# DLRM tower: block-diagonal alpha preparation on 128 partitions, a re-laid early arena, and transposes moved to the head of each group

A Trainium2 kernel in raw Bass, reviewed for correctness before it was run.

## The reference

~~~python
import numpy as np
import jax
import jax.numpy as jnp
def _softmax(x, axis=-1):
    return jax.nn.softmax(x, axis=axis)
def _gelu(x):
    return jax.nn.gelu(x, approximate=True)
def _silu(x):
    return jax.nn.silu(x)
def _sigmoid(x):
    return jax.nn.sigmoid(x)
def _layernorm(x, axis=-1, eps=1e-05):
    m = jnp.mean(x, axis=axis, keepdims=True)
    v = jnp.var(x, axis=axis, keepdims=True)
    return (x - m) / jnp.sqrt(v + eps)
def _scatter_add(tgt, idx, src, axis=0):
    return tgt.at[idx].add(src)
def _segment_sum(src, seg, n):
    return jax.ops.segment_sum(src, seg, n)
kernel_name = 'mk_dlrm_tower_d1_rec_r8_0c36bf'
def setup_inputs(seed: int=0):
    np.random.seed(seed)
    _w = jnp.asarray
    def _rec_inputs():
        import jax
        import jax.numpy as jnp
        _tk = jax.random.key(seed)
        dense_ctx = jax.random.normal(jax.random.fold_in(_tk, 190), (2048, 16), jnp.float32)
        ids = jnp.stack([jax.random.randint(jax.random.fold_in(_tk, 200 + f), (2048,), 0, v, jnp.int32) for f, v in enumerate([12500, 1250, 1000, 1250, 12500, 125000, 125000, 125000, 1250, 1000, 12500, 1000, 1250, 12500, 1250, 1250])], axis=1)
        tbl_0 = 0.05 * jax.random.normal(jax.random.fold_in(_tk, 500 + 0), (12500, 16), jnp.float32)
        tbl_1 = 0.05 * jax.random.normal(jax.random.fold_in(_tk, 500 + 1), (1250, 16), jnp.float32)
        tbl_2 = 0.05 * jax.random.normal(jax.random.fold_in(_tk, 500 + 2), (1000, 16), jnp.float32)
        tbl_3 = 0.05 * jax.random.normal(jax.random.fold_in(_tk, 500 + 3), (1250, 16), jnp.float32)
        tbl_4 = 0.05 * jax.random.normal(jax.random.fold_in(_tk, 500 + 4), (12500, 16), jnp.float32)
        tbl_5 = 0.05 * jax.random.normal(jax.random.fold_in(_tk, 500 + 5), (125000, 16), jnp.float32)
        tbl_6 = 0.05 * jax.random.normal(jax.random.fold_in(_tk, 500 + 6), (125000, 16), jnp.float32)
        tbl_7 = 0.05 * jax.random.normal(jax.random.fold_in(_tk, 500 + 7), (125000, 16), jnp.float32)
        tbl_8 = 0.05 * jax.random.normal(jax.random.fold_in(_tk, 500 + 8), (1250, 16), jnp.float32)
        tbl_9 = 0.05 * jax.random.normal(jax.random.fold_in(_tk, 500 + 9), (1000, 16), jnp.float32)
        tbl_10 = 0.05 * jax.random.normal(jax.random.fold_in(_tk, 500 + 10), (12500, 16), jnp.float32)
        tbl_11 = 0.05 * jax.random.normal(jax.random.fold_in(_tk, 500 + 11), (1000, 16), jnp.float32)
        tbl_12 = 0.05 * jax.random.normal(jax.random.fold_in(_tk, 500 + 12), (1250, 16), jnp.float32)
        tbl_13 = 0.05 * jax.random.normal(jax.random.fold_in(_tk, 500 + 13), (12500, 16), jnp.float32)
        tbl_14 = 0.05 * jax.random.normal(jax.random.fold_in(_tk, 500 + 14), (1250, 16), jnp.float32)
        tbl_15 = 0.05 * jax.random.normal(jax.random.fold_in(_tk, 500 + 15), (1250, 16), jnp.float32)
        _rk = jax.random.fold_in(_tk, 7)
        r_x0 = -0.000233584 + 0.999828 * jax.random.normal(jax.random.fold_in(_rk, 101), (2048, 39, 16), jnp.float32)
        W_top1 = 0.0606339 * jax.random.normal(jax.random.fold_in(_tk, 801), (272, 512), jnp.float32)
        W_top2 = 0.0441942 * jax.random.normal(jax.random.fold_in(_tk, 802), (512, 256), jnp.float32)
        W_top3 = 0.0625 * jax.random.normal(jax.random.fold_in(_tk, 803), (256, 1), jnp.float32)
        b_top1 = jnp.zeros((512,), jnp.float32)
        b_top2 = jnp.zeros((256,), jnp.float32)
        return (dense_ctx, ids, tbl_0, tbl_1, tbl_2, tbl_3, tbl_4, tbl_5, tbl_6, tbl_7, tbl_8, tbl_9, tbl_10, tbl_11, tbl_12, tbl_13, tbl_14, tbl_15, r_x0, W_top1, b_top1, W_top2, b_top2, W_top3)
    dense_ctx, ids, tbl_0, tbl_1, tbl_2, tbl_3, tbl_4, tbl_5, tbl_6, tbl_7, tbl_8, tbl_9, tbl_10, tbl_11, tbl_12, tbl_13, tbl_14, tbl_15, r_x0, W_top1, b_top1, W_top2, b_top2, W_top3 = _rec_inputs()
    def _L0_rec_setup():
        import jax, jax.numpy as jnp
        import numpy as np
        B, S, F, D, K = (1024, 16, 39, 16, 16)
        key = jax.random.key(seed)
        k1, k2, k3, k4, k5 = jax.random.split(key, 5)
        xl = jax.random.normal(k1, (B, S, D), dtype=jnp.float32)
        x0 = jax.random.normal(k2, (B, F, D), dtype=jnp.float32)
        w = jnp.broadcast_to(jnp.eye(D, dtype=jnp.float32), (K, D, D)) + 0.02 * jax.random.normal(k3, (K, D, D), dtype=jnp.float32)
        alpha = jnp.ones((S * F, K), dtype=jnp.float32) + 0.02 * jax.random.normal(k4, (S * F, K), dtype=jnp.float32)
        hv = jnp.ones((K, D, 1), dtype=jnp.float32) + 0.02 * jax.random.normal(k5, (K, D, 1), dtype=jnp.float32)
        return {'xl': xl, 'x0': x0, 'w': w, 'alpha': alpha, 'hv': hv}
    _L0_rec_all = _L0_rec_setup()
    _L0_rec_in = {k: v for k, v in _L0_rec_all.items() if k in ('w', 'alpha', 'hv')}
    del _L0_rec_all
    return {'dense_ctx': dense_ctx, 'ids': ids, 'tbl_0': tbl_0, 'tbl_1': tbl_1, 'tbl_2': tbl_2, 'tbl_3': tbl_3, 'tbl_4': tbl_4, 'tbl_5': tbl_5, 'tbl_6': tbl_6, 'tbl_7': tbl_7, 'tbl_8': tbl_8, 'tbl_9': tbl_9, 'tbl_10': tbl_10, 'tbl_11': tbl_11, 'tbl_12': tbl_12, 'tbl_13': tbl_13, 'tbl_14': tbl_14, 'tbl_15': tbl_15, 'r_x0': r_x0, 'W_top1': W_top1, 'b_top1': b_top1, 'W_top2': W_top2, 'b_top2': b_top2, 'W_top3': W_top3, 'L0_rec_w': _L0_rec_in['w'], 'L0_rec_alpha': _L0_rec_in['alpha'], 'L0_rec_hv': _L0_rec_in['hv']}
def reference(dense_ctx, ids, tbl_0, tbl_1, tbl_2, tbl_3, tbl_4, tbl_5, tbl_6, tbl_7, tbl_8, tbl_9, tbl_10, tbl_11, tbl_12, tbl_13, tbl_14, tbl_15, r_x0, W_top1, b_top1, W_top2, b_top2, W_top3, L0_rec_w, L0_rec_alpha, L0_rec_hv):
    import jax
    import jax.numpy as jnp
    def _L0_rec_ref(xl, x0, w, alpha, hv):
        import jax, jax.numpy as jnp
        import numpy as np
        B, S, F, D, K = (1024, 16, 39, 16, 16)
        b, s, d = xl.shape
        f = x0.shape[1]
        A = jnp.repeat(x0, s, axis=1)
        Bm = jnp.repeat(xl, f, axis=2).reshape(b, s * f, d)
        out = jnp.einsum('bnh,bnd,nk,khd,kd->bkh', A, Bm, alpha, w, hv[..., 0])
        return out
    e = jnp.stack([tbl_0[ids[:, 0]], tbl_1[ids[:, 1]], tbl_2[ids[:, 2]], tbl_3[ids[:, 3]], tbl_4[ids[:, 4]], tbl_5[ids[:, 5]], tbl_6[ids[:, 6]], tbl_7[ids[:, 7]], tbl_8[ids[:, 8]], tbl_9[ids[:, 9]], tbl_10[ids[:, 10]], tbl_11[ids[:, 11]], tbl_12[ids[:, 12]], tbl_13[ids[:, 13]], tbl_14[ids[:, 14]], tbl_15[ids[:, 15]]], axis=1)
    z = _L0_rec_ref(e, r_x0, L0_rec_w, L0_rec_alpha, L0_rec_hv)
    z = z.reshape(z.shape[0], -1)
    h = jnp.concatenate([z, dense_ctx], axis=1)
    h = jnp.maximum(h @ W_top1 + b_top1, 0.0)
    h = jnp.maximum(h @ W_top2 + b_top2, 0.0)
    y = h @ W_top3
    return y
_drawn_inputs = setup_inputs
def setup_inputs(seed=0):
    import zlib
    import numpy as np
    out = dict(_drawn_inputs(seed))
    spreads = {'b_top1': (0.0, 0.1), 'b_top2': (0.0, 0.1)}
    factors = {}
    for name, (base, spread) in spreads.items():
        noise = np.random.default_rng([zlib.crc32(name.encode()), seed]).standard_normal(out[name].shape)
        drawn = base * np.exp(spread * noise) if base else spread * noise
        out[name] = jnp.asarray(drawn.astype(out[name].dtype))
    for name, factor in factors.items():
        out[name] = (out[name] * factor).astype(out[name].dtype)
    return out
~~~

## The kernel before

This version passed the check below.

~~~python
from contextlib import ExitStack
import numpy as np
import concourse.bass as bass
from concourse import mybir
F32 = mybir.dt.float32
F16 = mybir.dt.float16
BF16 = mybir.dt.bfloat16
I32 = mybir.dt.int32
ALU = mybir.AluOpType
ACT = mybir.ActivationFunctionType
AX_X = mybir.AxisListType.X
P = 128
VOCAB = [12500, 1250, 1000, 1250, 12500, 125000, 125000, 125000, 1250, 1000, 12500, 1000, 1250, 12500, 1250, 1250]
B, F, H, D, K = 2048, 39, 16, 16, 16
S = len(VOCAB)
E = S * D
REP = F
BLOCK = S * D
J = 8
ONE_HOT = [2, 9, 11, 1, 3, 8, 12, 14]
GATHERED = [s for s in range(S) if s not in ONE_HOT]
RC = 125
CHUNKS = [VOCAB[s] // RC for s in ONE_HOT]
CHUNK0 = [sum(CHUNKS[:n]) for n in range(len(ONE_HOT))]
NCHUNK = sum(CHUNKS)
PARTS = 3
TILES = B // P
GB = 256
TPG = GB // P
SLOTS = 3
GROUPS = B // GB
HP = H // 2
FM = 32
MC = J // 2
NC = MC + 1
EXW = MC * P + P
XLP = (NC + 1) // 2
N1, N2 = 512, 256
DC = 16
def first_value(f):
    return BLOCK * f // REP
def spread_runs():
    runs = []
    for lo, hi in ((0, FM), (FM, F)):
        for odd in (0, 1):
            fs = list(range(lo + odd, hi, 2))
            while fs:
                n = 1
                while n < len(fs) and first_value(fs[n]) == first_value(fs[0]) + 13 * n:
                    n += 1
                n -= n > 1 and first_value(fs[n - 1]) + J > E
                width = min(J, E - first_value(fs[0]))
                runs.append((fs[0], n, first_value(fs[0]), width))
                fs = fs[n:]
    return runs
RUNS = spread_runs()
def shape_constants():
    e = np.arange(F * BLOCK).reshape(F, D, D)
    first = np.array([first_value(f) for f in range(F)])[:, None, None, None]
    slot = (e[:, :, None, :] // REP) == first + np.arange(J)[None, None, :, None]
    slot_mask = slot.transpose(1, 0, 2, 3).reshape(D, F * P).astype(np.float32)
    slot_block = (np.arange(P)[:, None] // D == np.arange(J)[None]).astype(np.float32)
    rows = np.arange(P)
    half = np.stack([rows // FM % 2 == 0, rows // FM % 2 == 1, rows // 64 == 0, rows // 64 == 1], 1)
    table_row = np.concatenate([np.arange(P)[:, None] * c + np.arange(c) for c in CHUNKS], 1)
    return slot_mask, np.concatenate([slot_block, half, table_row], 1).astype(np.float32)
def dlrm_tower(nc, ids, ids_t, small_tables, tables, x0_g, dense_t, alpha, w_hv, w1z, w1d, w2, b2, w3,
               slot_mask, masks, y):
    with ExitStack() as ctx:
        def sb(name, shape, dt=F32):
            return ctx.enter_context(nc.sbuf_tensor(name, shape, dt))
        def sem(name):
            return ctx.enter_context(nc.semaphore(name))
        ident = sb("ident", [P, P])
        ids_sb = sb("ids_sb", [P, TILES, S], I32)
        e_all = sb("e_all", [P, TILES * E])
        spread = sb("spread", [P, 2, TPG, EXW])
        xl = sb("xl", [P, 2, NC, GB])
        x0_main = sb("x0_main", [P, 2, HP, GB])
        x0_last = sb("x0_last", [P, 2, HP, GB])
        prod = sb("prod", [P, NC, HP, GB])
        coef = sb("coef", [P, NC, HP, 2 * K])
        z_sb = sb("z_sb", [P, 2, 2, GB])
        h1_sb = sb("h1_sb", [P, N1 // P, GB])
        h2_sb = sb("h2_sb", [P, N2 // P, GB])
        y_sb = sb("y_sb", [1, B])
        dense_sb = sb("dense_sb", [DC + 1, B])
        w1z_sb = sb("w1z_sb", [P, 2, N1])
        w1d_sb = sb("w1d_sb", [DC + 1, N1])
        w2_sb = sb("w2_sb", [P, N1 // P, N2])
        b2_sb = sb("b2_sb", [P, N2 // P])
        w3_sb = sb("w3_sb", [P, N2 // P])
        masks_sb = sb("masks_sb", [P, J + 4 + NCHUNK])
        block_sb, half_sb, row_sb = masks_sb[:, 0:J], masks_sb[:, J:J + 4], masks_sb[0:RC, J + 4:J + 4 + NCHUNK]
        parts = sb("parts", [RC, NCHUNK, PARTS, D], BF16)
        ids_i = sb("ids_i", [RC, 2, B], I32)
        ids_h = sb("ids_h", [RC, 2, B], F16)
        onehot = sb("onehot", [RC, SLOTS, B], BF16)
        alpha_sb = sb("alpha_sb", [D, F, K])
        w_hv_sb = sb("w_hv_sb", [P, K * H + K])
        wh_sb = sb("wh_sb", [P, K, H])
        bsum_sb = sb("bsum_sb", [P, F + 1, K])
        arena = prod[:, :, :, :].rearrange("p c h b -> p (c h b)")
        at = [0]
        def early(n):
            at[0] += n
            assert at[0] <= NC * HP * GB
            return arena[:, at[0] - n:at[0]]
        mask_sb = early(F * P)[0:D, :]
        wblock = early(K * J * H).rearrange("p (k j h) -> p k j h", k=K, j=J)
        blast = early(K * 8 * J).rearrange("p (k f j) -> p k f j", k=K, j=J)
        table_sb = early(NCHUNK * D)[0:RC, :].rearrange("p (c d) -> p c d", d=D)
        rest_sb = arena[0:RC, 0:NCHUNK * D].rearrange("p (c d) -> p c d", d=D)
        bank = [ctx.enter_context(nc.psum_tensor(f"bank{i}", [P, 512], F32)) for i in range(8)]
        z_ps = bank[0:2]
        t_ps = bank[2:4]
        h1_ps = bank[4:6]
        h2_ps = bank[6]
        y_ps = bank[7]
        look_ps = [bank[4:6], bank[6:8]]
        b_ps, c_ps, c4_ps = bank[0:2], bank[2], bank[3]
        prep_in = sem("prep_in")
        masks_in = sem("masks_in")
        coef_in = sem("coef_in")
        table_in = sem("table_in")
        mlp_in = sem("mlp_in")
        pads_done = sem("pads_done")
        ident_done = sem("ident_done")
        ids_in = sem("ids_in")
        staged = [sem(f"staged{i}") for i in range(2)]
        ids_ready = sem("ids_ready")
        wh_done = sem("wh_done")
        bsum_done = sem("bsum_done")
        bsum_copied = sem("bsum_copied")
        lhs_done = sem("lhs_done")
        c_done = sem("c_done")
        coef_done = sem("coef_done")
        split_step = sem("split_step")
        onehot_ready = sem("onehot_ready")
        onehot_used = sem("onehot_used")
        looked_up = sem("looked_up")
        gathered = [sem(f"gathered{i}") for i in range(2)]
        x0_in = [sem(f"x0_in{i}") for i in range(2)]
        spread_ready = sem("spread_ready")
        transposed = sem("transposed")
        xl_ready = sem("xl_ready")
        product_ready = sem("product_ready")
        contracted = sem("contracted")
        z_ready = sem("z_ready")
        h1_summed = sem("h1_summed")
        h1_ready = sem("h1_ready")
        h2_summed = sem("h2_summed")
        h2_ready = sem("h2_ready")
        y_summed = sem("y_summed")
        y_ready = sem("y_ready")
        stored = sem("stored")
        PREP_LOADS, MLP_LOADS, X0_LOADS = 2, 6, 4
        def groups(eng, body):
            for g in (0, 1):
                body(g, g % 2)
            with eng.Fori(1, GROUPS // 2 - 1) as pair:
                for p in range(2):
                    body(pair * 2 + p, p)
            for g in (GROUPS - 2, GROUPS - 1):
                body(g, g % 2)
        block = ctx.enter_context(nc.Block())
        @block.sync
        def _(sp):
            sp.dma_start(masks_sb[:, :], masks).then_inc(masks_in, 16)
            sp.dma_start(table_sb, small_tables.rearrange("p (c d) -> p c d", d=D)).then_inc(table_in, 16)
            sp.dma_start(mask_sb, slot_mask).then_inc(prep_in, 16)
            sp.dma_start(alpha_sb[:, :, :], alpha.rearrange("(f n) k -> n f k", n=D)).then_inc(prep_in, 16)
            sp.dma_start(w_hv_sb[:, :], w_hv.unsqueeze(0).broadcast_to([J, D, K * H + K])).then_inc(coef_in, 16)
            def load_x0(g, p):
                if not isinstance(g, int) or g >= 2:
                    sp.wait_ge(product_ready, NC * (g - 1))
                mine = x0_g[bass.ds(g, 1)]
                for j in range(2):
                    sp.dma_start(x0_main[64 * j:64 * j + 2 * FM, p, :, :],
                                 mine[0, :, 0:FM, :]).then_inc(x0_in[p], 16)
                for odd in range(2):
                    sp.dma_start(x0_last[64 * odd:64 * odd + 64, p, :, :],
                                 mine[0, odd, FM:FM + 8, :].unsqueeze(1).broadcast_to(
                                     [8, J, HP * GB])).then_inc(x0_in[p], 16)
            load_x0(0, 0)
            load_x0(1, 1)
            sp.dma_start(w1z_sb[:, :, :], w1z.rearrange("(a p) n -> p a n", p=P)).then_inc(mlp_in, 16)
            sp.dma_start(w1d_sb[:, :], w1d).then_inc(mlp_in, 16)
            sp.dma_start(w2_sb[:, :, :], w2.rearrange("(a p) n -> p a n", p=P)).then_inc(mlp_in, 16)
            sp.dma_start(w3_sb[:, :], w3.rearrange("(a p) n -> p (a n)", p=P),
                         allow_slow_non_contiguous=True).then_inc(mlp_in, 16)
            sp.dma_start(dense_sb[:, :], dense_t).then_inc(mlp_in, 16)
            with sp.Fori(1, GROUPS // 2) as pair:
                for p in range(2):
                    load_x0(pair * 2 + p, p)
            sp.wait_ge(y_ready, GROUPS)
            sp.dma_start(y.rearrange("b a -> a b"), y_sb[:, :]).then_inc(stored, 16)
            sp.wait_ge(stored, 16)
        @block.gpsimd
        def _(pool):
            pool.dma_start(ids_sb[:, :, :], ids.rearrange("(t p) s -> p t s", p=P)).then_inc(ids_in, 16)
            pool.memset(ident[:, :], 0.0).then_inc(ident_done, 1)
            pool.wait_ge(ident_done, 1)
            pool.affine_select(out=ident[:, :], in_=ident[:, :], compare_op=ALU.not_equal, fill=1.0, base=0,
                               pattern=[[-1, P]], channel_multiplier=1).then_inc(ident_done, 1)
            pool.wait_ge(ids_in, 16)
            per_group = 16 * TPG * len(GATHERED)
            for g in range(GROUPS):
                if g >= 2:
                    pool.wait_ge(gathered[g % 2], per_group * (g // 2))
                for t in range(g * TPG, (g + 1) * TPG):
                    for s in GATHERED:
                        pool.indirect_dma_start(
                            out=e_all[:, t * E + s * D:t * E + (s + 1) * D], out_offset=None,
                            in_=tables[s], in_offset=bass.IndirectOffsetOnAxis(ap=ids_sb[:, t, s:s + 1], axis=0),
                        ).then_inc(gathered[g % 2], 16)
        @block.scalar
        def _(act):
            def stage_ids(n):
                act.dma_start(ids_i[:, n % 2, :], ids_t[n:n + 1, :].broadcast_to([RC, B])).then_inc(staged[n % 2], 16)
            stage_ids(0)
            stage_ids(1)
            act.dma_start(b2_sb[:, :], b2.rearrange("(a p) -> p a", p=P), allow_slow_non_contiguous=True).then_inc(mlp_in, 16)
            for n in range(len(ONE_HOT)):
                act.wait_ge(staged[n % 2], 16 * (n // 2 + 1))
                if n >= 2:
                    act.wait_ge(onehot_ready, CHUNK0[n - 1])
                act.activation(ids_h[:, n % 2, :], ids_i[:, n % 2, :], ACT.Copy).then_inc(ids_ready, 1)
                if n + 2 < len(ONE_HOT):
                    act.wait_ge(ids_ready, n + 1)
                    stage_ids(n + 2)
            def spread_group(g, p):
                if isinstance(g, int):
                    act.wait_ge(gathered[p], 16 * TPG * len(GATHERED) * (g // 2 + 1))
                else:
                    act.wait_ge(gathered[p], (g + (2 - p)) * (8 * TPG * len(GATHERED)))
                last = None
                for f0, count, i0, width in RUNS:
                    for odd in range(2):
                        src = window(g, i0, count, width)
                        if f0 < FM:
                            dst = spread[:, p, :, 0:MC * P].rearrange("p t (j h f) -> p t j h f", j=J, h=2)[
                                :, :, 0:width, odd, f0:f0 + 2 * count - 1:2]
                        else:
                            dst = spread[:, p, :, MC * P:EXW].rearrange("p t (h f j) -> p t h f j", h=2, f=8)[
                                :, :, odd, f0 - FM:f0 - FM + 2 * count - 1:2, 0:width].rearrange("p t f j -> p t j f")
                        last = act.activation(dst, src, ACT.Copy)
                last.then_inc(spread_ready, 1)
            def window(g, i0, count, width):
                first = e_all[:, bass.ds(g * (TPG * E) + i0, 1)]
                return bass.AP(first.tensor, first.offset, [list(first.ap[0]), [E, TPG], [1, width], [13, count]])
            def copy_xl(g, p):
                for i in range(XLP):
                    act.wait_ge(transposed, XLP * g + (i + 1))
                    n = min(2, NC - 2 * i)
                    act.activation(xl[:, p, 2 * i:2 * i + n, :],
                                   t_ps[(p + i) % 2][:, 0:n * GB].rearrange("p (a b) -> p a b", a=n),
                                   ACT.Copy).then_inc(xl_ready, 1)
            def relu1(m):
                for i in range(2):
                    act.wait_ge(h1_summed, 2 * m + (i + 1))
                    act.activation(h1_sb[:, 2 * i:2 * i + 2, :],
                                   h1_ps[i][:, :].rearrange("p (a b) -> p a b", a=2), ACT.Relu).then_inc(h1_ready, 1)
            def relu2(m):
                act.wait_ge(h2_summed, m + 1)
                for a in range(2):
                    act.activation(h2_sb[:, a, :], h2_ps[:, a * GB:(a + 1) * GB], ACT.Relu,
                                   bias=b2_sb[:, a:a + 1]).then_inc(h2_ready, 1)
            def copy_y(m):
                act.wait_ge(y_summed, m + 1)
                act.activation(y_sb[:, bass.ds(m * GB, GB)], y_ps[0:1, 0:GB], ACT.Copy).then_inc(y_ready, 1)
            def copy_z(g, p):
                act.wait_ge(contracted, NC * (g + 1))
                act.activation(z_sb[:, p, :, :], z_ps[p][:, :].rearrange("p (a b) -> p a b", a=2),
                               ACT.Copy).then_inc(z_ready, 1)
            act.wait_ge(looked_up, 2 * len(ONE_HOT))
            act.wait_ge(pads_done, 2)
            act.wait_ge(mlp_in, 16 * (MLP_LOADS))
            spread_group(0, 0)
            copy_xl(0, 0)
            spread_group(1, 1)
            def body(g, p):
                before = not isinstance(g, int) or g > 0
                if before:
                    relu1(g - 1)
                if not isinstance(g, int) or g < GROUPS - 1:
                    copy_xl(g + 1, 1 - p)
                if before:
                    relu2(g - 1)
                if not isinstance(g, int) or g < GROUPS - 2:
                    spread_group(g + 2, p)
                if before:
                    copy_y(g - 1)
                copy_z(g, p)
            groups(act, body)
            relu1(GROUPS - 1)
            relu2(GROUPS - 1)
            copy_y(GROUPS - 1)
        @block.vector
        def _(dve):
            pads = spread[:, :, :, MC * P:EXW].rearrange("p a t (h c) -> p (a t) h c", h=2)
            dve.memset(pads[:, :, :, (F - FM) * J - 1:64], 0.0).then_inc(pads_done, 1)
            dve.memset(bsum_sb[:, F:F + 1, :], 0.0).then_inc(pads_done, 1)
            def split_tables():
                dve.wait_ge(table_in, 16)
                dve.wait_ge(bsum_done, 1)
                dve.tensor_copy(parts[:, :, 0, :], table_sb).then_inc(split_step, 1)
                dve.wait_ge(split_step, 1)
                dve.tensor_tensor(rest_sb, table_sb, parts[:, :, 0, :], ALU.subtract).then_inc(split_step, 1)
                dve.wait_ge(split_step, 2)
                dve.tensor_copy(parts[:, :, 1, :], rest_sb).then_inc(split_step, 1)
                dve.wait_ge(split_step, 3)
                dve.tensor_tensor(parts[:, :, 2, :], rest_sb, parts[:, :, 1, :], ALU.subtract).then_inc(split_step, 1)
            def coef_operands():
                dve.wait_ge(coef_in, 16)
                dve.tensor_tensor(wh_sb[:, :, :], w_hv_sb[:, 0:K * H].rearrange("p (k h) -> p k h", k=K),
                                  w_hv_sb[:, K * H:].unsqueeze(2).broadcast_to([P, K, H]), ALU.mult).then_inc(wh_done, 1)
                dve.wait_ge(wh_done, 1)
                dve.tensor_tensor(wblock, wh_sb[:, :, :].unsqueeze(2).broadcast_to([P, K, J, H]),
                                  block_sb.unsqueeze(1).unsqueeze(3).broadcast_to([P, K, J, H]),
                                  ALU.mult).then_inc(lhs_done, 1)
                dve.wait_ge(bsum_done, 1)
                dve.tensor_copy(bsum_sb[:, 0:FM, :],
                                b_ps[0][:, :].rearrange("p (f k) -> p f k", k=K)).then_inc(bsum_copied, 1)
                dve.tensor_copy(bsum_sb[:, FM:F, :],
                                b_ps[1][:, 0:(F - FM) * K].rearrange("p (f k) -> p f k", k=K)).then_inc(bsum_copied, 1)
                dve.wait_ge(bsum_copied, 2)
                dve.wait_ge(pads_done, 2)
                dve.tensor_tensor(blast,
                                  bsum_sb[:, FM:F + 1, :].rearrange("p f k -> p k f").unsqueeze(3).broadcast_to(
                                      [P, K, 8, J]),
                                  block_sb.unsqueeze(1).unsqueeze(2).broadcast_to([P, K, 8, J]),
                                  ALU.mult).then_inc(lhs_done, 1)
            def copy_coef():
                dve.wait_ge(c_done, 1)
                for h in range(2):
                    dve.tensor_scalar(
                        coef[:, 0:MC, :, h * K:(h + 1) * K].rearrange("p c a k -> p (c a) k"),
                        c_ps[:, :].rearrange("p (k c) -> p c k", k=K), half_sb[:, h:h + 1], None,
                        ALU.mult).then_inc(coef_done, 1)
                    dve.tensor_scalar(
                        coef[:, MC, :, h * K:(h + 1) * K],
                        c4_ps[:, 0:K * HP].rearrange("p (k a) -> p a k", k=K), half_sb[:, 2 + h:3 + h], None,
                        ALU.mult).then_inc(coef_done, 1)
            def make_onehot(n, c):
                at = CHUNK0[n] + c
                if at >= SLOTS:
                    dve.wait_ge(onehot_used, at - SLOTS + 1)
                dve.tensor_scalar(onehot[:, at % SLOTS, :], ids_h[:, n % 2, :], row_sb[:, at:at + 1], None,
                                  ALU.is_equal).then_inc(onehot_ready, 1)
            def take_rows(n):
                dve.wait_ge(onehot_used, CHUNK0[n] + CHUNKS[n])
                s = ONE_HOT[n]
                for a in range(2):
                    dve.tensor_reduce(
                        e_all[:, :].rearrange("p (t i) -> p t i", i=E)[:, 8 * a:8 * a + 8, s * D:(s + 1) * D],
                        look_ps[n % 2][a][:, 0:8 * PARTS * D].rearrange("p (t c d) -> p t d c", t=8, c=PARTS),
                        AX_X, ALU.add).then_inc(looked_up, 1)
            dve.wait_ge(masks_in, 16)
            split_tables()
            for n in range(len(ONE_HOT)):
                dve.wait_ge(ids_ready, n + 1)
                for c in range(CHUNKS[n]):
                    make_onehot(n, c)
                    if n > 0 and c == SLOTS:
                        take_rows(n - 1)
                if n == 0:
                    coef_operands()
                if n == 1:
                    copy_coef()
            take_rows(len(ONE_HOT) - 1)
            def body(g, p):
                if isinstance(g, int):
                    dve.wait_ge(x0_in[p], 16 * X0_LOADS * (g // 2 + 1))
                else:
                    dve.wait_ge(x0_in[p], (g + (2 - p)) * (8 * X0_LOADS))
                for c in range(NC):
                    dve.wait_ge(xl_ready, XLP * g + (c // 2 + 1))
                    if not isinstance(g, int) or g > 0:
                        dve.wait_ge(contracted, NC * (g - 1) + (c + 1))
                    x0 = x0_main if c < MC else x0_last
                    dve.tensor_tensor(prod[:, c, :, :], x0[:, p, :, :],
                                      xl[:, p, c, :].unsqueeze(1).broadcast_to([P, HP, GB]),
                                      ALU.mult).then_inc(product_ready, 1)
            groups(dve, body)
        @block.tensor
        def _(pe):
            def sum_alpha():
                for f in range(F):
                    last = pe.matmul(b_ps[f // FM][:, f % FM * K:(f % FM + 1) * K], mask_sb[:, f * P:(f + 1) * P],
                                     alpha_sb[:, f, :], start=True, stop=True)
                last.then_inc(bsum_done, 1)
            def make_coef():
                pe.wait_ge(bsum_copied, 2)
                pe.wait_ge(lhs_done, 2)
                for k in range(K):
                    for j in range(2):
                        for odd in range(2):
                            row = 64 * j + 32 * odd
                            pe.matmul(c_ps[row:row + FM, k * MC * HP:(k + 1) * MC * HP], bsum_sb[:, 0:FM, k],
                                      wblock[:, k, j::2, odd::2], start=True, stop=True)
                for k in range(K):
                    for odd in range(2):
                        last = pe.matmul(c4_ps[64 * odd:64 * odd + 64, k * HP:(k + 1) * HP],
                                         blast[:, k, :, :].rearrange("p f j -> p (f j)"),
                                         wh_sb[:, k, odd::2], start=True, stop=True)
                last.then_inc(c_done, 1)
            def look_up(n, c):
                at = CHUNK0[n] + c
                if c == 0 and n >= 2:
                    pe.wait_ge(looked_up, 2 * (n - 1))
                pe.wait_ge(onehot_ready, at + 1)
                for t in range(TILES):
                    last = pe.matmul(look_ps[n % 2][t // 8][:, t % 8 * PARTS * D:(t % 8 + 1) * PARTS * D],
                                     onehot[:, at % SLOTS, t * P:(t + 1) * P],
                                     parts[:, at, :, :].rearrange("p c d -> p (c d)"),
                                     start=(c == 0 and t % 8 == 0), stop=(c == CHUNKS[n] - 1),
                                     skip_group_check=True)
                last.then_inc(onehot_used, 1)
            pe.wait_ge(prep_in, 16 * PREP_LOADS)
            sum_alpha()
            pe.wait_ge(split_step, 4)
            for n in range(len(ONE_HOT)):
                for c in range(CHUNKS[n]):
                    look_up(n, c)
                if n == 0:
                    make_coef()
            def transpose_values(g, p):
                pe.wait_ge(spread_ready, g + 1)
                for i in range(XLP):
                    if not isinstance(g, int) or g > 0 or i >= 2:
                        pe.wait_ge(xl_ready, XLP * g + (i - 1))
                    for c in range(2 * i, min(2 * i + 2, NC)):
                        for t in range(TPG):
                            col = c % 2 * GB + t * P
                            last = pe.transpose(t_ps[(p + i) % 2][:, col:col + P],
                                                spread[:, p, t, c * P:(c + 1) * P], ident[:, :])
                    last.then_inc(transposed, 1)
            def contract(g, p, c):
                pe.wait_ge(product_ready, NC * g + (c + 1))
                for a in range(2):
                    for q in range(4):
                        last = pe.matmul(z_ps[p][32 * q:32 * q + 32, a * GB:(a + 1) * GB], coef[:, c, 4 * a + q, :],
                                         prod[:, c, 4 * a + q, :], start=(c == 0 and a == 0), stop=(c == NC - 1),
                                         skip_group_check=True)
                last.then_inc(contracted, 1)
            def layer1(m, p, i):
                for a in range(2):
                    out = h1_ps[i][:, a * GB:(a + 1) * GB]
                    cols = slice((2 * i + a) * P, (2 * i + a + 1) * P)
                    pe.matmul(out, w1d_sb[:, cols], dense_cols(m), start=True, stop=False)
                    pe.matmul(out, w1z_sb[:, 0, cols], z_sb[:, p, 0, :], start=False, stop=False)
                    last = pe.matmul(out, w1z_sb[:, 1, cols], z_sb[:, p, 1, :], start=False, stop=True)
                last.then_inc(h1_summed, 1)
            def dense_cols(m):
                return dense_sb[:, bass.ds(m * GB, GB)]
            def layer2(m):
                pe.wait_ge(h1_ready, 2 * m + 2)
                for a in range(2):
                    for c in range(N1 // P):
                        last = pe.matmul(h2_ps[:, a * GB:(a + 1) * GB], w2_sb[:, c, a * P:(a + 1) * P],
                                         h1_sb[:, c, :], start=(c == 0), stop=(c == N1 // P - 1))
                last.then_inc(h2_summed, 1)
            def layer3(m):
                pe.wait_ge(h2_ready, 2 * m + 2)
                for a in range(2):
                    last = pe.matmul(y_ps[0:1, 0:GB], w3_sb[:, a:a + 1], h2_sb[:, a, :], start=(a == 0), stop=(a == 1))
                last.then_inc(y_summed, 1)
            pe.wait_ge(ident_done, 2)
            pe.wait_ge(coef_done, 4)
            pe.wait_ge(mlp_in, 16 * (MLP_LOADS))
            pe.wait_ge(looked_up, 2 * len(ONE_HOT))
            def body(g, p):
                before = not isinstance(g, int) or g > 0
                after = not isinstance(g, int) or g < GROUPS - 1
                contract(g, p, 0)
                if before:
                    pe.wait_ge(z_ready, g)
                    layer1(g - 1, 1 - p, 0)
                contract(g, p, 1)
                if before:
                    layer1(g - 1, 1 - p, 1)
                contract(g, p, 2)
                if after:
                    transpose_values(g + 1, 1 - p)
                contract(g, p, 3)
                if before:
                    layer2(g - 1)
                contract(g, p, 4)
                if before:
                    layer3(g - 1)
            transpose_values(0, 0)
            groups(pe, body)
            pe.wait_ge(z_ready, GROUPS)
            m, p = GROUPS - 1, (GROUPS - 1) % 2
            layer1(m, p, 0)
            layer1(m, p, 1)
            layer2(m)
            layer3(m)
def kernel(dense_ctx, ids, r_x0, W_top1, b_top1, W_top2, b_top2, W_top3, L0_rec_w, L0_rec_alpha, L0_rec_hv, **tables):
    import numpy as _np
    import concourse.bacc as _bacc
    from concourse import mybir as _mybir
    from concourse.bass_utils import run_bass_kernel_spmd as _run
    flat = lambda a: _np.ascontiguousarray(_np.asarray(a))
    ids, w1, hv = flat(ids), flat(W_top1), flat(L0_rec_hv)
    slot_mask, masks = shape_constants()
    x0 = _np.zeros((B, FM + 8, H), _np.float32)
    x0[:, 0:F] = flat(r_x0)
    arrays = {
        "ids": ids,
        "ids_t": flat(ids[:, ONE_HOT].T),
        **{f"tbl_{s}": flat(tables[f"tbl_{s}"]) for s in GATHERED},
        "x0_g": flat(x0.reshape(GROUPS, GB, FM + 8, HP, 2).transpose(0, 4, 2, 3, 1).reshape(GROUPS, 2, FM + 8, HP * GB)),
        "small_tables": _np.concatenate([flat(tables[f"tbl_{s}"]).reshape(RC, -1) for s in ONE_HOT], 1),
        "dense_t": _np.concatenate([flat(dense_ctx).T, _np.ones((1, B), _np.float32)], 0),
        "alpha": flat(L0_rec_alpha),
        "w_hv": _np.concatenate([flat(L0_rec_w).transpose(2, 0, 1).reshape(D, K * H), hv[:, :, 0].T], 1),
        "w1z": flat(w1[:K * H].reshape(K, H, N1).transpose(1, 0, 2).reshape(K * H, N1)),
        "w1d": _np.concatenate([w1[K * H:], flat(b_top1)[None]], 0),
        "w2": flat(W_top2),
        "b2": flat(b_top2),
        "w3": flat(W_top3),
        "slot_mask": slot_mask,
        "masks": masks,
    }
    nc = _bacc.Bacc("TRN2", target_bir_lowering=False, num_devices=1)
    aps = {n: nc.dram_tensor(n, a.shape, _mybir.dt.from_np(a.dtype), kind="ExternalInput").ap() for n, a in arrays.items()}
    table_aps = {s: aps.pop(f"tbl_{s}") for s in GATHERED}
    y = nc.dram_tensor("y", (B, 1), _mybir.dt.float32, kind="ExternalOutput").ap()
    dlrm_tower(nc, tables=table_aps, y=y, **aps)
    return _run(nc, [arrays], core_ids=[0]).results[0]["y"]
~~~

## The change

The alpha reduction that used 39 matmuls of 16-row contraction becomes five full 128-row matmuls. Eight features share the partition axis, and VectorE spreads alpha into a block-diagonal moving operand with `block_sb`. The smaller mask frees arena space, so the table remainder gets its own region and the table split no longer waits for the alpha sums. A padded 40th feature of zeros replaces a memset. In the main loop the next group's transposes and their copies out of PSUM move to the front of each group's work, so that the products are fed earlier.

~~~diff
--- before.py
+++ after.py
@@ -29,8 +29,9 @@
 TPG = GB // P
 SLOTS = 3
 GROUPS = B // GB
 HP = H // 2
+F8 = -(-F // 8)
 FM = 32
 MC = J // 2
 NC = MC + 1
 EXW = MC * P + P
@@ -57,9 +58,11 @@
 def shape_constants():
     e = np.arange(F * BLOCK).reshape(F, D, D)
     first = np.array([first_value(f) for f in range(F)])[:, None, None, None]
     slot = (e[:, :, None, :] // REP) == first + np.arange(J)[None, None, :, None]
-    slot_mask = slot.transpose(1, 0, 2, 3).reshape(D, F * P).astype(np.float32)
+    slot_mask = np.zeros((F8 * 8, D, P), np.float32)
+    slot_mask[0:F] = slot.reshape(F, D, P)
+    slot_mask = slot_mask.reshape(F8, P, P).transpose(1, 0, 2).reshape(P, F8 * P)
     slot_block = (np.arange(P)[:, None] // D == np.arange(J)[None]).astype(np.float32)
     rows = np.arange(P)
     half = np.stack([rows // FM % 2 == 0, rows // FM % 2 == 1, rows // 64 == 0, rows // 64 == 1], 1)
     table_row = np.concatenate([np.arange(P)[:, None] * c + np.arange(c) for c in CHUNKS], 1)
@@ -95,9 +98,9 @@
         parts = sb("parts", [RC, NCHUNK, PARTS, D], BF16)
         ids_i = sb("ids_i", [RC, 2, B], I32)
         ids_h = sb("ids_h", [RC, 2, B], F16)
         onehot = sb("onehot", [RC, SLOTS, B], BF16)
-        alpha_sb = sb("alpha_sb", [D, F, K])
+        alpha_sb = sb("alpha_sb", [P, F8, K])
         w_hv_sb = sb("w_hv_sb", [P, K * H + K])
         wh_sb = sb("wh_sb", [P, K, H])
         bsum_sb = sb("bsum_sb", [P, F + 1, K])
         arena = prod[:, :, :, :].rearrange("p c h b -> p (c h b)")
@@ -105,13 +108,14 @@
         def early(n):
             at[0] += n
             assert at[0] <= NC * HP * GB
             return arena[:, at[0] - n:at[0]]
-        mask_sb = early(F * P)[0:D, :]
+        mask_sb = early(F8 * P)
+        alpha_block = early(F8 * 8 * K).rearrange("p (c f k) -> p c f k", c=F8, f=8)
         wblock = early(K * J * H).rearrange("p (k j h) -> p k j h", k=K, j=J)
         blast = early(K * 8 * J).rearrange("p (k f j) -> p k f j", k=K, j=J)
         table_sb = early(NCHUNK * D)[0:RC, :].rearrange("p (c d) -> p c d", d=D)
-        rest_sb = arena[0:RC, 0:NCHUNK * D].rearrange("p (c d) -> p c d", d=D)
+        rest_sb = early(NCHUNK * D)[0:RC, :].rearrange("p (c d) -> p c d", d=D)
         bank = [ctx.enter_context(nc.psum_tensor(f"bank{i}", [P, 512], F32)) for i in range(8)]
         z_ps = bank[0:2]
         t_ps = bank[2:4]
         h1_ps = bank[4:6]
@@ -129,8 +133,9 @@
         ids_in = sem("ids_in")
         staged = [sem(f"staged{i}") for i in range(2)]
         ids_ready = sem("ids_ready")
         wh_done = sem("wh_done")
+        alpha_spread = sem("alpha_spread")
         bsum_done = sem("bsum_done")
         bsum_copied = sem("bsum_copied")
         lhs_done = sem("lhs_done")
         c_done = sem("c_done")
@@ -166,11 +171,11 @@
         block = ctx.enter_context(nc.Block())
         @block.sync
         def _(sp):
             sp.dma_start(masks_sb[:, :], masks).then_inc(masks_in, 16)
+            sp.dma_start(mask_sb, slot_mask).then_inc(prep_in, 16)
             sp.dma_start(table_sb, small_tables.rearrange("p (c d) -> p c d", d=D)).then_inc(table_in, 16)
-            sp.dma_start(mask_sb, slot_mask).then_inc(prep_in, 16)
-            sp.dma_start(alpha_sb[:, :, :], alpha.rearrange("(f n) k -> n f k", n=D)).then_inc(prep_in, 16)
+            sp.dma_start(alpha_sb[:, :, :], alpha.rearrange("(c p) k -> p c k", p=P)).then_inc(prep_in, 16)
             sp.dma_start(w_hv_sb[:, :], w_hv.unsqueeze(0).broadcast_to([J, D, K * H + K])).then_inc(coef_in, 16)
             def load_x0(g, p):
                 if not isinstance(g, int) or g >= 2:
                     sp.wait_ge(product_ready, NC * (g - 1))
@@ -273,19 +278,19 @@
                 act.wait_ge(contracted, NC * (g + 1))
                 act.activation(z_sb[:, p, :, :], z_ps[p][:, :].rearrange("p (a b) -> p a b", a=2),
                                ACT.Copy).then_inc(z_ready, 1)
             act.wait_ge(looked_up, 2 * len(ONE_HOT))
-            act.wait_ge(pads_done, 2)
+            act.wait_ge(pads_done, 1)
             act.wait_ge(mlp_in, 16 * (MLP_LOADS))
             spread_group(0, 0)
             copy_xl(0, 0)
             spread_group(1, 1)
             def body(g, p):
                 before = not isinstance(g, int) or g > 0
-                if before:
-                    relu1(g - 1)
                 if not isinstance(g, int) or g < GROUPS - 1:
                     copy_xl(g + 1, 1 - p)
+                if before:
+                    relu1(g - 1)
                 if before:
                     relu2(g - 1)
                 if not isinstance(g, int) or g < GROUPS - 2:
                     spread_group(g + 2, p)
@@ -299,12 +304,10 @@
         @block.vector
         def _(dve):
             pads = spread[:, :, :, MC * P:EXW].rearrange("p a t (h c) -> p (a t) h c", h=2)
             dve.memset(pads[:, :, :, (F - FM) * J - 1:64], 0.0).then_inc(pads_done, 1)
-            dve.memset(bsum_sb[:, F:F + 1, :], 0.0).then_inc(pads_done, 1)
             def split_tables():
                 dve.wait_ge(table_in, 16)
-                dve.wait_ge(bsum_done, 1)
                 dve.tensor_copy(parts[:, :, 0, :], table_sb).then_inc(split_step, 1)
                 dve.wait_ge(split_step, 1)
                 dve.tensor_tensor(rest_sb, table_sb, parts[:, :, 0, :], ALU.subtract).then_inc(split_step, 1)
                 dve.wait_ge(split_step, 2)
@@ -321,12 +324,11 @@
                                   ALU.mult).then_inc(lhs_done, 1)
                 dve.wait_ge(bsum_done, 1)
                 dve.tensor_copy(bsum_sb[:, 0:FM, :],
                                 b_ps[0][:, :].rearrange("p (f k) -> p f k", k=K)).then_inc(bsum_copied, 1)
-                dve.tensor_copy(bsum_sb[:, FM:F, :],
-                                b_ps[1][:, 0:(F - FM) * K].rearrange("p (f k) -> p f k", k=K)).then_inc(bsum_copied, 1)
+                dve.tensor_copy(bsum_sb[:, FM:FM + 8, :],
+                                b_ps[1][:, 0:8 * K].rearrange("p (f k) -> p f k", k=K)).then_inc(bsum_copied, 1)
                 dve.wait_ge(bsum_copied, 2)
-                dve.wait_ge(pads_done, 2)
                 dve.tensor_tensor(blast,
                                   bsum_sb[:, FM:F + 1, :].rearrange("p f k -> p k f").unsqueeze(3).broadcast_to(
                                       [P, K, 8, J]),
                                   block_sb.unsqueeze(1).unsqueeze(2).broadcast_to([P, K, 8, J]),
@@ -356,8 +358,12 @@
                         e_all[:, :].rearrange("p (t i) -> p t i", i=E)[:, 8 * a:8 * a + 8, s * D:(s + 1) * D],
                         look_ps[n % 2][a][:, 0:8 * PARTS * D].rearrange("p (t c d) -> p t d c", t=8, c=PARTS),
                         AX_X, ALU.add).then_inc(looked_up, 1)
             dve.wait_ge(masks_in, 16)
+            dve.wait_ge(prep_in, 16 * PREP_LOADS)
+            dve.tensor_tensor(alpha_block, alpha_sb[:, :, :].unsqueeze(2).broadcast_to([P, F8, 8, K]),
+                              block_sb.unsqueeze(1).unsqueeze(3).broadcast_to([P, F8, 8, K]),
+                              ALU.mult).then_inc(alpha_spread, 1)
             split_tables()
             for n in range(len(ONE_HOT)):
                 dve.wait_ge(ids_ready, n + 1)
                 for c in range(CHUNKS[n]):
@@ -385,11 +391,11 @@
             groups(dve, body)
         @block.tensor
         def _(pe):
             def sum_alpha():
-                for f in range(F):
-                    last = pe.matmul(b_ps[f // FM][:, f % FM * K:(f % FM + 1) * K], mask_sb[:, f * P:(f + 1) * P],
-                                     alpha_sb[:, f, :], start=True, stop=True)
+                for c in range(F8):
+                    last = pe.matmul(b_ps[c // 4][:, c % 4 * P:(c % 4 + 1) * P], mask_sb[:, c * P:(c + 1) * P],
+                                     alpha_block[:, c, :, :].rearrange("p f k -> p (f k)"), start=True, stop=True)
                 last.then_inc(bsum_done, 1)
             def make_coef():
                 pe.wait_ge(bsum_copied, 2)
                 pe.wait_ge(lhs_done, 2)
@@ -417,8 +423,9 @@
                                      start=(c == 0 and t % 8 == 0), stop=(c == CHUNKS[n] - 1),
                                      skip_group_check=True)
                 last.then_inc(onehot_used, 1)
             pe.wait_ge(prep_in, 16 * PREP_LOADS)
+            pe.wait_ge(alpha_spread, 1)
             sum_alpha()
             pe.wait_ge(split_step, 4)
             for n in range(len(ONE_HOT)):
                 for c in range(CHUNKS[n]):
@@ -472,18 +479,18 @@
             pe.wait_ge(looked_up, 2 * len(ONE_HOT))
             def body(g, p):
                 before = not isinstance(g, int) or g > 0
                 after = not isinstance(g, int) or g < GROUPS - 1
+                if after:
+                    transpose_values(g + 1, 1 - p)
                 contract(g, p, 0)
                 if before:
                     pe.wait_ge(z_ready, g)
                     layer1(g - 1, 1 - p, 0)
                 contract(g, p, 1)
                 if before:
                     layer1(g - 1, 1 - p, 1)
                 contract(g, p, 2)
-                if after:
-                    transpose_values(g + 1, 1 - p)
                 contract(g, p, 3)
                 if before:
                     layer2(g - 1)
                 contract(g, p, 4)
@@ -513,9 +520,9 @@
         **{f"tbl_{s}": flat(tables[f"tbl_{s}"]) for s in GATHERED},
         "x0_g": flat(x0.reshape(GROUPS, GB, FM + 8, HP, 2).transpose(0, 4, 2, 3, 1).reshape(GROUPS, 2, FM + 8, HP * GB)),
         "small_tables": _np.concatenate([flat(tables[f"tbl_{s}"]).reshape(RC, -1) for s in ONE_HOT], 1),
         "dense_t": _np.concatenate([flat(dense_ctx).T, _np.ones((1, B), _np.float32)], 0),
-        "alpha": flat(L0_rec_alpha),
+        "alpha": _np.concatenate([flat(L0_rec_alpha), _np.zeros(((8 * F8 - F) * S, K), _np.float32)], 0),
         "w_hv": _np.concatenate([flat(L0_rec_w).transpose(2, 0, 1).reshape(D, K * H), hv[:, :, 0].T], 1),
         "w1z": flat(w1[:K * H].reshape(K, H, N1).transpose(1, 0, 2).reshape(K * H, N1)),
         "w1d": _np.concatenate([w1[K * H:], flat(b_top1)[None]], 0),
         "w2": flat(W_top2),
~~~

## The check

The check is the build for the chip, then a run in the instruction-level simulator with its race detector on. The run must end, and the outputs must be finite and agree with the reference within bounds. The ways it can end:

A. it passes
B. a data race: two accesses to the same memory (SBUF, PSUM or DRAM) that nothing orders, a PSUM bank conflict among them
C. a semaphore race: a wait that different increments can meet, or an increment or clear that is not ordered with a wait and can change what the wait sees
D. deadlock or hang: instructions wait on each other for ever, whether the build finds the cycle, the simulator stops, or the run times out
E. NaN or inf turns up in an output or on the way
F. wrong values: finite, but they differ from the reference by more than the check allows
G. a read of memory that was never written or still holds another tile's data, or an access out of bounds
H. the build refuses the kernel: no space, an operand or instruction that the hardware rules do not allow, or a check of the builder such as low-precision accumulation
I. the chip stops the program with an error

## The review, before the run

**Layout of the alpha sums.** `slot_mask` is padded to 40 features and becomes row `f8*16+n`, column `c*128+(j,d)`. `alpha` is padded by (40-39)*16 = 16 zero rows to 640, and `"(c p) k -> p c k"` gives the same row index. `alpha_block[p,c,f,k]` keeps alpha only where `p//16 == f`. The matmul therefore yields the sum over n for feature 8c+f at column `f*16+k` of its 128-column slice. Chunks 0 to 3 fill bank 0 in the order of f. Chunk 4 fills columns 0:128 of bank 1, which `b_ps[1][:, 0:8 * K]` reads in full. Feature 39 comes out as zero, so dropping the `bsum_sb` memset leaves nothing unwritten.

**PSUM flags.** Each chunk has `start=True, stop=True` on disjoint columns. A later start clears bits and not data, and no group stays open across another.

**Arena.** The sizes are 640 + 640 + 2048 + 1024 + 1184 + 1184 = 6720, against 10240. `rest_sb` (5536:6720) no longer lies over the mask, so the removed `dve.wait_ge(bsum_done, 1)` in `split_tables` guarded only an overlap that is gone.

**Arena overwritten by `prod`.** PE's reads of the mask and `alpha_block` end at `bsum_done`, which VectorE still awaits in `coef_operands`. `wblock` and `blast` end at `c_done`, awaited in `copy_coef`. `table_sb` and `rest_sb` are read only by VectorE, with the `split_step` chain intact. The DMA writes are covered by `prep_in` and `table_in`, both awaited by VectorE.

**Preparation semaphores.** `prep_in` gets two loads, and both waits are for 32. `alpha_spread` goes 0 to 1 and PE waits for 1. `pads_done` now has one increment; ScalarE waits for 1 and the wait for 2 on VectorE is gone. VectorE reaches `alpha_spread` without needing PE, so no cycle forms.

**Transposes at the head of PE's `body` (least trusted).** `copy_xl(g+1, 1-p)` overwrites `xl[1-p]`, last read by the products of group g-1. The old position was behind `contract(g,p,2)`. Now PE has passed only `contract(g-1, ., 4)`, which waited for `product_ready` at 5(g-1)+5 = 5g. That is every product of g-1, so the `transposed` wait still orders the overwrite.

**Transpose banks.** Copies count 3 per group. Transpose i of group g waits for 3g+i-1, and its bank was last used by copy number 3g+i-2 counting from zero. The bank is therefore free in every case.

**Deadlock.** In body g, PE needs `spread_ready` g+2, from `spread_group(g+1)` in ScalarE's body g-1. It then needs `xl_ready` up to 3g+4, the first copy of `copy_xl(g+1)`. ScalarE now issues that copy ahead of `relu1(g-1)`, matching PE, which runs `layer1(g-1)` after the transposes. The preceding `copy_y(g-2)` and `copy_z(g-1)` need only work from PE's body g-1. Trip 0 needs `xl_ready` 2, 3 and 4; the fourth is the first act of ScalarE's body 0. In trip 7 both sides skip the transposes and copies.

**Other reused buffers.**
- `spread[p]`: `copy_xl(g)` waited for all three transposes of g before `spread_group(g+2, p)` writes.
- `z_ps[p]`: PE waited for `z_ready` g-1 in body g-1.
- `z_sb[p]`: `relu1(g-1)` precedes `copy_z(g)`, so `layer1(g-2)` has ended.
- `h1_ps`: `layer2(m-1)` waits for both ReLUs before the next `layer1`.
- `h1_sb`: `relu2(m-1)` waits for `layer2(m-1)` before `relu1(m)`.
- `h2_sb`: `copy_y(m-1)` waits for `layer3(m-1)` before `relu2(m)`.
- `y_ps`: `h2_ready` for m follows `copy_y(m-1)` in ScalarE's order.

**Operands.** The new `tensor_tensor` has three free dimensions, as `wblock` already has, and both inputs start at partition 0. Each new matmul writes 128 fp32 columns, inside one bank. The Trainium skill (PSUM page) allows 512.

**Numerics.** The extra contraction rows multiply by exact zeros that are finite and written.

Chances: A 94%, B 2%, C 0.5%, D 1%, E 0.5%, F 1%, G 0.5%, H 0.4%, I 0.1%.

Forecast: A

## The result

The version passed the check.

## Which parts matter

Each of these was run through the same check:

- the change without its part at lines 284 to 328 (from `if before:`) of the kernel before: deadlocked ("DeadlockException: Deadlock detected! / simulate(): machine quiescent with 52 timeline(s) still parked — deadlock: /   core 0 I-2745: parked on DeviceAcquire { device: Engine { engine: PE, component: WAIT_STAGE }, role: OTHER, parts: DeviceParts { mask: 65535, mode: 0 } }")
- the change without its part at lines 360 to 421 (from `split_tables()`) of the kernel before: was refused by the build ("IndexError: slice (Some(640), Some(768), None) for dimension 1 is out of range [0, 640] for [128, 640] /   line 533, in kernel: dlrm_tower(nc, tables=table_aps, y=y, **aps) /   line 388, in dlrm_tower: @block.tensor")

## Why

**Two moves that belong together.** PE now runs `transpose_values(g + 1, 1 - p)` first in its `body`, ahead of `layer1(g - 1, ...)`. ScalarE now runs `copy_xl(g + 1, 1 - p)` ahead of `relu1(g - 1)`, so both engines meet the two tasks in the same order.

The run without the part at lines 284 to 328 deadlocked, and PE's wait stage is in the message. That part also holds the `bsum_sb` lines, `dve.wait_ge(bsum_done, 1)` and `dve.wait_ge(pads_done, 2)`. These close no cycle: the restored memset gives the second `pads_done`, and VectorE issues the `alpha_spread` increment before `split_tables()`, so PE can finish `sum_alpha()`.

What closes is the old ScalarE order, at group 1:
- **Code order on PE in `body(1, 1)`:** `transpose_values(2, 0)`, then `layer1(0, 0, 0)` behind it.
- **Old code order on ScalarE in `body(1, 1)`:** `relu1(0)`, then `copy_xl(2, 0)` behind it.
- **PE waits** at its third transpose step: `XLP * g + (i - 1)` is 3*2 + 1 = 7. Only six copies precede, three each for groups 0 and 1; the seventh is in `copy_xl(2, 0)`.
- **ScalarE waits** in `relu1(0)` for `h1_summed` 1, which comes from `layer1(0, 0, 0)`.

The message names no semaphore, so the place is a count from the code.

**`xl` reuse.** `copy_xl(g + 1, 1 - p)` overwrites what the products of g-1 read. PE passed `contract(g - 1, ., 4)`, whose wait is `NC * g + (c + 1)` with g-1 and c = 4, thus 5g: every product of g-1. The `transposed` increment carries this to ScalarE. ScalarE's own order gives the same a second time: `copy_z(g - 1, .)`, last in its body g-1, waits for `contracted` 5g, which follows those products. By the code, transposes placed one `contract` earlier would therefore deadlock, since their third step waits for the first copy of `copy_xl(g + 1)`, which stands behind that `copy_z` (not run).

**Transpose banks.** Step i of group g writes bank `(p + i) % 2`, and the wait for 3g + i - 1 copies covers that bank's previous copy.

**Alpha sums.** The mask is 5*128 = 640 columns wide, and the new loop takes five slices of 128. The run without lines 360 to 421 was refused: "slice (Some(640), Some(768), None) for dimension 1 is out of range [0, 640]". That is the old `f * P` slice at f = 5, so the old loop does not fit the new mask. The run says nothing of values or of `alpha_spread`.

Values hold because `block_sb` keeps alpha only on the sixteen rows of its own feature, and the other terms are written zeros. Column `f*16+k` of chunk c is then feature 8c+f, the order that both `bsum_copied` copies expect. Feature 39 is zero from the padding, so the memset could go. `pe.wait_ge(alpha_spread, 1)` orders VectorE's write before PE's read; without it a race is expected (not run).

**Arena.** `rest_sb` has its own columns, 5536:6720 of 10240. That is why `split_tables` may drop `dve.wait_ge(bsum_done, 1)`. Had it stayed at 0:1184, it would overwrite `mask_sb` (0:640) and part of `alpha_block` (640:1280) with nothing ordering it after PE's reads (not run).

**Not settled.** No run separates the ScalarE swap from the other lines of its part. No run tests `alpha_spread`, the `rest_sb` move or the padding alone, and none shows a speed gain.

## On a chip

No run on a chip is shown, so timing and any gain are open. The Trainium skill's PSUM page says two engines on one bank and quadrant at once raise an error instead of stalling. By the code, the transpose steps and ScalarE's copies are kept apart per bank by `transposed` and `xl_ready`, but only the simulator has tested it.

## The review in hindsight

The review was right. The deciding step was its "Deadlock" paragraph: it computed the largest `xl_ready` that PE needs, 3g+4, found it to be the first copy of `copy_xl(g+1)`, and noted that ScalarE "now issues that copy ahead of `relu1(g-1)`, matching PE". The run without the part that holds this swap deadlocked, which agrees with this reading.

Its second strong step was the `xl` reuse at the place it trusted least. It did not stop at "a semaphore is there", but showed that the wait of `contract(g-1, ., 4)` amounts to 5g, exactly the products of g-1.

The arena ranges and the 640-column mask were also given as numbers. The refused run confirms the mask width. No real flaw is visible.

## What to carry to other kernels

When a task moves forward in one engine's program, list the waits it carries and find where the other engine signals them. If that signal stands behind a wait for something the first engine now does later, the two engines wait on each other unless the other program changes too; here the run without the part that holds ScalarE's swap deadlocked. When an operand is re-laid, check every loop that slices it against the new width, as the refused run shows.
